# Full language-model tower layer in hand-synchronised form: token field, recurrence and expert layer across five engines

A Trainium2 kernel in raw Bass, reviewed for correctness before it was run.

## The reference

~~~python
import numpy as np
import jax
import jax.numpy as jnp
def _softmax(x, axis=-1):
    return jax.nn.softmax(x, axis=axis)
def _gelu(x):
    return jax.nn.gelu(x, approximate=True)
def _silu(x):
    return jax.nn.silu(x)
def _sigmoid(x):
    return jax.nn.sigmoid(x)
def _layernorm(x, axis=-1, eps=1e-05):
    m = jnp.mean(x, axis=axis, keepdims=True)
    v = jnp.var(x, axis=axis, keepdims=True)
    return (x - m) / jnp.sqrt(v + eps)
def _scatter_add(tgt, idx, src, axis=0):
    return tgt.at[idx].add(src)
def _segment_sum(src, seg, n):
    return jax.ops.segment_sum(src, seg, n)
kernel_name = 'mk_lm_tower_d1_tok_ids256_r4_f9e41c'
def setup_inputs(seed: int=0):
    np.random.seed(seed)
    _w = jnp.asarray
    def _rec_inputs():
        import jax
        import jax.numpy as jnp
        _rk = jax.random.key(seed)
        x = jax.random.randint(jax.random.fold_in(_rk, 1), (16, 128), 0, 64, jnp.int32)
        fside_BS_continuous_positions = jax.random.uniform(jax.random.fold_in(_rk, 21), (16, 128), jnp.float32, 0.0, 0.999927)
        return (x, fside_BS_continuous_positions)
    x, fside_BS_continuous_positions = _rec_inputs()
    def _L0_tok_setup():
        import jax, jax.numpy as jnp
        import numpy as np
        N_SCALES = 4
        def _conv1d(x, w, b, pad):
            y = jax.lax.conv_general_dilated(x, w, window_strides=(1,), padding=[(pad, pad)], dimension_numbers=('NCH', 'OIH', 'NCH'))
            return y + b[None, :, None]
        key = jax.random.key(seed)
        ks = jax.random.split(key, 12)
        B, S, P, D = (8, 512, 512, 64)
        byte_sequence = jax.random.randint(ks[0], (B, S), 0, 64, dtype=jnp.int64)
        continuous_positions = jax.random.uniform(ks[1], (B, P), dtype=jnp.float32)
        emb = jax.random.normal(ks[2], (64, D), dtype=jnp.float32)
        locality_shapes = jax.random.normal(ks[3], (64, 4), dtype=jnp.float32)
        w1 = jax.random.normal(ks[4], (128, 64, 7), dtype=jnp.float32) * 0.02
        b1 = jnp.zeros((128,), dtype=jnp.float32)
        w2 = jax.random.normal(ks[5], (64, 128, 5), dtype=jnp.float32) * 0.02
        b2 = jnp.zeros((64,), dtype=jnp.float32)
        w3 = jax.random.normal(ks[6], (1, 64, 3), dtype=jnp.float32) * 0.02
        b3 = jnp.zeros((1,), dtype=jnp.float32)
        multiscale_widths = jnp.array([0.01, 0.02, 0.05, 0.1], dtype=jnp.float32)
        scale_weights = jnp.ones((4,), dtype=jnp.float32)
        return {'byte_sequence': byte_sequence, 'continuous_positions': continuous_positions, 'emb': emb, 'locality_shapes': locality_shapes, 'w1': w1, 'b1': b1, 'w2': w2, 'b2': b2, 'w3': w3, 'b3': b3, 'multiscale_widths': multiscale_widths, 'scale_weights': scale_weights}
    _L0_tok_all = _L0_tok_setup()
    _L0_tok_in = {k: v for k, v in _L0_tok_all.items() if k in ('emb', 'locality_shapes', 'w1', 'b1', 'w2', 'b2', 'w3', 'b3', 'multiscale_widths', 'scale_weights')}
    del _L0_tok_all
    def _L0_attn_setup():
        import jax, jax.numpy as jnp
        import numpy as np
        import math
        key = jax.random.key(seed)
        ks = jax.random.split(key, 7)
        d_input, d_state, d_output = (64, 64, 64)
        B_, S_ = (8, 1024)
        x = jax.random.normal(ks[0], (B_, S_, d_input), dtype=jnp.float32)
        log_lambda_real = jax.random.normal(ks[1], (d_state,), dtype=jnp.float32)
        lambda_imag = jax.random.normal(ks[2], (d_state,), dtype=jnp.float32)
        dt = jnp.clip(0.01 + jax.random.normal(ks[3], (d_state,), dtype=jnp.float32) * 0.01, 0.005, 0.1)
        log_dt = jnp.log(dt)
        B = jax.random.normal(ks[4], (d_state, d_input), dtype=jnp.float32) / d_state ** 0.5
        C_real = jax.random.normal(ks[5], (d_output, d_state), dtype=jnp.float32) / d_state ** 0.5
        C_imag = jax.random.normal(ks[6], (d_output, d_state), dtype=jnp.float32) / d_state ** 0.5
        return {'x': x, 'log_lambda_real': log_lambda_real, 'lambda_imag': lambda_imag, 'log_dt': log_dt, 'B': B, 'C_real': C_real, 'C_imag': C_imag}
    _L0_attn_all = _L0_attn_setup()
    _L0_attn_in = {k: v for k, v in _L0_attn_all.items() if k in ('log_lambda_real', 'lambda_imag', 'log_dt', 'B', 'C_real', 'C_imag')}
    del _L0_attn_all
    def _L0_ffn_setup():
        import jax, jax.numpy as jnp
        import numpy as np
        C = 64
        HID = 256
        E = 8
        TEMP = 1.0
        key = jax.random.key(seed)
        ks = jax.random.split(key, 7)
        x = jax.random.normal(ks[0], (8, 4096, C), dtype=jnp.float32)
        W1 = jax.random.normal(ks[1], (C, HID), dtype=jnp.float32) * 0.02
        b1 = jnp.zeros((HID,), dtype=jnp.float32)
        Wg = jax.random.normal(ks[2], (HID, E), dtype=jnp.float32) * 0.02
        bg = jnp.zeros((E,), dtype=jnp.float32)
        Wd = jax.random.normal(ks[3], (E, HID, C), dtype=jnp.float32) * 0.02
        bd = jnp.zeros((E, C), dtype=jnp.float32)
        return {'x': x, 'W1': W1, 'b1': b1, 'Wg': Wg, 'bg': bg, 'Wd': Wd, 'bd': bd}
    _L0_ffn_all = _L0_ffn_setup()
    _L0_ffn_in = {k: v for k, v in _L0_ffn_all.items() if k in ('W1', 'b1', 'Wg', 'bg', 'Wd', 'bd')}
    del _L0_ffn_all
    return {'x': x, 'fside_BS_continuous_positions': fside_BS_continuous_positions, 'L0_tok_emb': _L0_tok_in['emb'], 'L0_tok_locality_shapes': _L0_tok_in['locality_shapes'], 'L0_tok_w1': _L0_tok_in['w1'], 'L0_tok_b1': _L0_tok_in['b1'], 'L0_tok_w2': _L0_tok_in['w2'], 'L0_tok_b2': _L0_tok_in['b2'], 'L0_tok_w3': _L0_tok_in['w3'], 'L0_tok_b3': _L0_tok_in['b3'], 'L0_tok_multiscale_widths': _L0_tok_in['multiscale_widths'], 'L0_tok_scale_weights': _L0_tok_in['scale_weights'], 'L0_attn_log_lambda_real': _L0_attn_in['log_lambda_real'], 'L0_attn_lambda_imag': _L0_attn_in['lambda_imag'], 'L0_attn_log_dt': _L0_attn_in['log_dt'], 'L0_attn_B': _L0_attn_in['B'], 'L0_attn_C_real': _L0_attn_in['C_real'], 'L0_attn_C_imag': _L0_attn_in['C_imag'], 'L0_ffn_W1': _L0_ffn_in['W1'], 'L0_ffn_b1': _L0_ffn_in['b1'], 'L0_ffn_Wg': _L0_ffn_in['Wg'], 'L0_ffn_bg': _L0_ffn_in['bg'], 'L0_ffn_Wd': _L0_ffn_in['Wd'], 'L0_ffn_bd': _L0_ffn_in['bd']}
def reference(x, fside_BS_continuous_positions, L0_tok_emb, L0_tok_locality_shapes, L0_tok_w1, L0_tok_b1, L0_tok_w2, L0_tok_b2, L0_tok_w3, L0_tok_b3, L0_tok_multiscale_widths, L0_tok_scale_weights, L0_attn_log_lambda_real, L0_attn_lambda_imag, L0_attn_log_dt, L0_attn_B, L0_attn_C_real, L0_attn_C_imag, L0_ffn_W1, L0_ffn_b1, L0_ffn_Wg, L0_ffn_bg, L0_ffn_Wd, L0_ffn_bd):
    import jax
    import jax.numpy as jnp
    def _L0_tok_ref(byte_sequence, continuous_positions, emb, locality_shapes, w1, b1, w2, b2, w3, b3, multiscale_widths, scale_weights):
        import jax, jax.numpy as jnp
        import numpy as np
        N_SCALES = 4
        def _conv1d(x, w, b, pad):
            y = jax.lax.conv_general_dilated(x, w, window_strides=(1,), padding=[(pad, pad)], dimension_numbers=('NCH', 'OIH', 'NCH'))
            return y + b[None, :, None]
        B, S = byte_sequence.shape
        P = continuous_positions.shape[1]
        amps = emb[byte_sequence]
        onehot = jax.nn.one_hot(byte_sequence, 64, dtype=jnp.float32)
        onehot = jnp.transpose(onehot, (0, 2, 1))
        h = jax.nn.gelu(_conv1d(onehot, w1, b1, 3), approximate=False)
        h = jax.nn.gelu(_conv1d(h, w2, b2, 2), approximate=False)
        ctx = jax.nn.sigmoid(_conv1d(h, w3, b3, 1))[:, 0, :]
        amps = amps * ctx[:, :, None]
        lp = locality_shapes[byte_sequence]
        byte_pos = jnp.linspace(0.0, 1.0, S, dtype=jnp.float32)
        center = byte_pos[None, :] + lp[..., 0] * 0.05
        xd = continuous_positions[:, None, :] - center[..., None]
        amp_scale = jax.nn.sigmoid(lp[..., 2])
        phase = lp[..., 3] * jnp.pi
        abs_w = jnp.abs(lp[..., 1])
        TWO_PI = 2.0 * jnp.pi
        basis_total = jnp.zeros((B, S, P), dtype=jnp.float32)
        for s in range(N_SCALES):
            width = abs_w * multiscale_widths[s] + 1e-05
            z = xd / width[..., None]
            basis = jnp.exp(-0.5 * z * z) * jnp.cos(phase[..., None] + TWO_PI * z)
            basis_total = basis_total + basis * (amp_scale[..., None] * scale_weights[s] ** 2)
        semantic_field = jnp.einsum('bsp,bsd->bpd', basis_total, amps)
        return semantic_field
    def _L0_attn_ref(x, log_lambda_real, lambda_imag, log_dt, B, C_real, C_imag):
        import jax, jax.numpy as jnp
        import numpy as np
        import math
        batch, seq_len, _ = x.shape
        Lambda = -jnp.exp(log_lambda_real) + 1j * lambda_imag
        dt = jnp.clip(jnp.exp(log_dt), 0.005, 0.1)
        denom = 1.0 - 0.5 * dt * Lambda
        A_bar = (1.0 + 0.5 * dt * Lambda) / denom
        B_bar = (dt / denom)[:, None] * B
        u = jnp.matmul(x, B_bar.real.T) + 1j * jnp.matmul(x, B_bar.imag.T)
        A_poles = jnp.broadcast_to(A_bar[:, None], (A_bar.shape[0], seq_len))
        A_cp = jnp.cumprod(A_poles, axis=1)
        A_powers = jnp.concatenate([jnp.ones_like(A_cp[:, :1]), A_cp[:, :-1]], axis=1)
        n_fft = 2 ** math.ceil(math.log2(seq_len * 2 - 1))
        u_t = jnp.swapaxes(u, 1, 2)
        u_f = jnp.fft.fft(u_t, n=n_fft, axis=-1)
        A_f = jnp.fft.fft(A_powers, n=n_fft, axis=-1)
        h = jnp.fft.ifft(u_f * A_f[None], n=n_fft, axis=-1)[..., :seq_len]
        h = jnp.swapaxes(h, 1, 2)
        C_c = C_real + 1j * C_imag
        return jnp.matmul(h, C_c.T).real
    def _L0_ffn_ref(x, W1, b1, Wg, bg, Wd, bd):
        import jax, jax.numpy as jnp
        import numpy as np
        C = 64
        HID = 256
        E = 8
        TEMP = 1.0
        orig_shape = x.shape
        xf = x.reshape(-1, orig_shape[-1])
        H = jax.nn.gelu(xf @ W1 + b1, approximate=False)
        probs = jax.nn.softmax((H @ Wg + bg) / TEMP, axis=-1)
        assign = jnp.argmax(probs, axis=-1)
        out = jnp.zeros_like(xf)
        for e in range(Wd.shape[0]):
            y = H @ Wd[e] + bd[e]
            sel = (assign == e)[:, None]
            out = out + jnp.where(sel, probs[:, e:e + 1] * y, 0.0)
        return out.reshape(orig_shape)
    h = _L0_tok_ref(x, fside_BS_continuous_positions, L0_tok_emb, L0_tok_locality_shapes, L0_tok_w1, L0_tok_b1, L0_tok_w2, L0_tok_b2, L0_tok_w3, L0_tok_b3, L0_tok_multiscale_widths, L0_tok_scale_weights)
    h = h + _L0_attn_ref(_layernorm(h, axis=-1), L0_attn_log_lambda_real, L0_attn_lambda_imag, L0_attn_log_dt, L0_attn_B, L0_attn_C_real, L0_attn_C_imag)
    h = h + _L0_ffn_ref(_layernorm(h, axis=-1), L0_ffn_W1, L0_ffn_b1, L0_ffn_Wg, L0_ffn_bg, L0_ffn_Wd, L0_ffn_bd)
    return h
_drawn_inputs = setup_inputs
def setup_inputs(seed=0):
    import zlib
    import numpy as np
    out = dict(_drawn_inputs(seed))
    spreads = {'L0_tok_b1': (0.0, 0.8),
     'L0_tok_b2': (0.0, 0.8),
     'L0_tok_scale_weights': (1.0, 0.2),
     'L0_ffn_b1': (0.0, 0.8),
     'L0_ffn_bg': (0.0, 0.533),
     'L0_ffn_bd': (0.0, 0.778)}
    factors = {'L0_tok_w1': 8.0,
     'L0_tok_w2': 8.0,
     'L0_tok_w3': 8.0,
     'L0_ffn_W1': 8.0,
     'L0_ffn_Wg': 8.0,
     'L0_ffn_Wd': 8.0}
    for name, (base, spread) in spreads.items():
        noise = np.random.default_rng([zlib.crc32(name.encode()), seed]).standard_normal(out[name].shape)
        drawn = base * np.exp(spread * noise) if base else spread * noise
        out[name] = jnp.asarray(drawn.astype(out[name].dtype))
    for name, factor in factors.items():
        out[name] = (out[name] * factor).astype(out[name].dtype)
    return out
~~~

## The kernel

A first version; none has passed the check yet.

The kernel computes the whole layer in one program: three convolutions and a wave-basis token field, a diagonal complex recurrence with layernorm, and a top-1 mixture of eight experts. Sixteen sequences go through as four groups of four in a software pipeline over the five engines, each hand-over carried by its own counting semaphore. The complex recurrence is rotated into a real decay, so that one scan per group serves the real and imaginary halves. One-hot products use three-part bf16 splits to keep fp32 accuracy, and dead SBUF and PSUM regions are used again for later stages.

~~~python
from contextlib import ExitStack
import concourse.bass as bass
import numpy as np
from concourse import mybir
ALU = mybir.AluOpType
ACT = mybir.ActivationFunctionType
F32 = mybir.dt.float32
BF16 = mybir.dt.bfloat16
I32 = mybir.dt.int32
P = 128
NB = 16
G = 4
GB = NB // G
T = GB * P
D = 64
V = 64
NL = 4
NS = 4
C1 = 128
K1, K2, K3 = 7, 5, 3
HID = 256
KH = HID // P
NE = 8
PADX = P + 6
PADH = P + 4
TURN = 2.0 ** 26
TURN_MASK = 0x3FFFFFC
PI_BELOW = 3.1415925
EPS = 1e-5
ROUND = 1.5 * 2.0 ** 23
STEPS = G + 4
FINISHED = (tuple(range(G - 2)), tuple(range(G - 2, G)))
def on(g):
    return 0 <= g < G
def columns(*parts):
    at, out = 0, {}
    for name, width in parts:
        out[name] = slice(at, at + width)
        at += width
    return out, at
SMALL, NSMALL = columns(
    ("shift", P + 2), ("half0", 1), ("half1", 1), ("value", 1), ("place", 1), ("emb", D + NL),
    ("b1", 1), ("b2", 1), ("b3", 1), ("widths", NS), ("weights", NS),
    ("log_re", 1), ("im", 1), ("log_dt", 1), ("w3", 2 * K3), ("ffn_b1", KH), ("bg", NE))
STATE, NSTATE = columns(("B", P), ("C_re", D), ("C_im", D), ("W1", HID), ("Wg", KH * NE))
def repeat(ap, axis, n):
    ap = ap.unsqueeze(axis)
    shape = list(ap.shape)
    shape[axis] = n
    return ap.broadcast_to(shape)
def tower(nc, x, positions, small, w1, w2, state, wd, bd, out):
    ctx = ExitStack()
    with ctx:
        def sb(name, shape, dt=F32):
            return ctx.enter_context(nc.sbuf_tensor(name, shape, dt))
        def sem(name):
            return ctx.enter_context(nc.semaphore(name))
        pair = [ctx.enter_context(nc.psum_tensor(f"pair{i}", [P, 2, T], F32)) for i in range(2)]
        bank = [pair[i // 2][:, i % 2, :] for i in range(4)]
        bank += [ctx.enter_context(nc.psum_tensor(f"bank{i}", [P, T], F32))[:, :] for i in range(4, 6)]
        chain_bank, logit_bank = bank[4], bank[5]
        hid_pair = ctx.enter_context(nc.psum_tensor("hid_pair", [P, 2, T], F32))
        bank += [hid_pair[:, i, :] for i in range(2)]
        sm = sb("sm", [P, NSMALL])
        w1_sb = sb("w1_sb", [P, 4, C1])
        w2_sb = sb("w2_sb", [P, K2, D])
        st_sb = sb("st_sb", [P, NSTATE])
        wd_sb = sb("wd_sb", [P, KH, NE * D])
        bd_sb = sb("bd_sb", [96, NE * D])
        posb = sb("posb", [P, NB, P])
        bytes_pad = sb("bytes_pad", [P, NB, PADX], I32)
        def col(name):
            return sm[:, SMALL[name]]
        identity = sm[:, SMALL["shift"].start + 1:SMALL["shift"].start + 1 + P]
        def shift(k):
            return sm[:, SMALL["shift"].start + k:SMALL["shift"].start + k + P]
        B_dup = st_sb[:, STATE["B"]]
        C_re = st_sb[:, STATE["C_re"]]
        W1 = st_sb[:, STATE["W1"]]
        Wg = st_sb[:, STATE["Wg"]].rearrange("p (k e) -> p k e", k=KH)
        onehot = sb("onehot", [P, NB, PADX], BF16)
        embp = [sb(f"embp{i}", [V, D + NL], BF16) for i in range(3)]
        embr = [sb(f"embr{i}", [V, D + NL]) for i in range(2)]
        w1p = [sb(f"w1p{i}", [P, 4, C1], BF16) for i in range(3)]
        w1r = [sb(f"w1r{i}", [P, 4, C1]) for i in range(2)]
        bdp = sb("bdp", [96, NE * D], BF16)
        bdh = [sb(f"bdh{i}", [96, NE * D], BF16) for i in range(2)]
        bdr = [sb(f"bdr{i}", [96, NE * D]) for i in range(2)]
        ones = sb("ones", [96, P], BF16)
        tok = sb("tok", [P, NB, D + NL])
        h1 = sb("h1", [P, NB, PADH])
        h2 = sb("h2", [P, G // 2, GB, P])
        taps = sb("taps", [P, NB, K3])
        neg_b3 = sb("neg_b3", [P, 1])
        ctx_exp = sb("ctx_exp", [P, NB])
        amp_exp = sb("amp_exp", [P, NB])
        amp_tmp = sb("amp_tmp", [P, 3, NB])
        gain = sb("gain", [P, NB])
        amps = sb("amps", [P, NB, D])
        center = sb("center", [P, NB])
        absw = sb("absw", [P, NB])
        inv_width = sb("inv_width", [P, G, NS, GB])
        width = sb("width", [P, G, NS, GB])
        phase_tmp = sb("phase_tmp", [P, 3, NB])
        phase = sb("phase", [P, G, NS, GB])
        scale_w = sb("scale_w", [P, NS])
        dist = sb("dist", [P, NB, P])
        picked = posb[:, 0:8, :].rearrange("p b t -> p (b t)").rearrange("p (g b d) -> p g b d", g=G, b=GB)
        wave = sb("wave", [P, G, NS * T])
        angle = sb("angle", [P, G, NS * T], I32)
        bell = sb("bell", [P, G, NS * T])
        basis = sb("basis", [P, G, T])
        neg_pi = sb("neg_pi", [P, 1])
        minus_half = sb("minus_half", [P, NB])
        zero_one = sb("zero_one", [P, 1])
        h_a = sb("h_a", [P, G, GB, D])
        h_b = sb("h_b", [P, G, GB, D])
        stats = sb("stats", [P, 2, G, GB, 6])
        mean_var = sb("mean_var", [P, 2, G, GB, 2])
        var_eps = sb("var_eps", [P, 2, G, GB])
        rstd = sb("rstd", [P, 2, G, GB])
        turned = wave[:, :, 0:2 * T].rearrange("p g (r t) -> p g r t", r=2)
        drive = wave[:, :, 2 * T:3 * T]
        modes = wave[:, :, 3 * T:4 * T]
        spent = angle[:, :, :].bitcast(F32)
        W = GB * D
        def spent_rows(k):
            return spent[:, :, k * W:(k + 1) * W].rearrange("p g (b d) -> p g b d", b=GB)
        cent, normed = [spent_rows(0), spent_rows(1)], [spent_rows(2), spent_rows(3)]
        xT, x2T = (spent[:, :, k * W:(k + 1) * W].rearrange("p g (b t) -> p g b t", b=2) for k in (4, 5))
        scaled, result = spent_rows(6), spent_rows(7)
        H = bell[:, :, 0:KH * T].rearrange("p g (k t) -> p g k t", k=KH)
        neg_C_im = sb("neg_C_im", [P, D])
        spar = sb("spar", [P, 32])
        powers = sb("powers", [P, 2, P + 1])
        ptmp = sb("ptmp", [P, 4, P])
        drive_tab = sb("drive_tab", [P, P])
        turn_tab = sb("turn_tab", [P, 2, P])
        decay = sb("decay", [P, GB, P])
        logits = sb("logits", [P, G, GB, NE])
        top = sb("top", [P, G, GB])
        below = sb("below", [P, G, GB, NE])
        chosen = sb("chosen", [P, G, GB, NE], I32)
        expl = sb("expl", [P, G, GB, NE])
        denom = sb("denom", [P, G, GB])
        prob = sb("prob", [P, G, GB])
        ld = {n: sem(f"ld_{n}") for n in ("x", "pos", "small", "w1", "w2", "state", "wd", "bd")}
        stored = sem("stored")
        dve_chain, pool_chain = sem("dve_chain"), sem("pool_chain")
        s_pad = sem("s_pad")
        s_cst = sem("s_cst")
        s_emb_split = sem("s_emb_split")
        s_onehot = sem("s_onehot")
        s_w1_split = sem("s_w1_split")
        s_bd_split = sem("s_bd_split")
        s_emb_mm, s_tok = sem("s_emb_mm"), sem("s_tok")
        s_conv1, s_h1 = sem("s_conv1"), sem("s_h1")
        s_conv2, s_h2 = sem("s_conv2"), sem("s_h2")
        s_taps_mm, s_taps = sem("s_taps_mm"), sem("s_taps")
        s_ctx_mm, s_ctx = sem("s_ctx_mm"), sem("s_ctx")
        s_amp_exp, s_negb3 = sem("s_amp_exp"), sem("s_negb3")
        s_gain, s_amps = sem("s_gain"), sem("s_amps")
        s_z, s_angle = sem("s_z"), sem("s_angle")
        s_square, s_bell, s_cos = sem("s_square"), sem("s_bell"), sem("s_cos")
        s_prod, s_basis = sem("s_prod"), sem("s_basis")
        s_sexp, s_spar_neg = sem("s_sexp"), sem("s_spar_neg")
        s_tables = sem("s_tables")
        s_field, s_ha = sem("s_field"), sem("s_ha")
        s_mv = [sem("s_mv0"), sem("s_mv1")]
        s_rstd = [sem("s_rstd0"), sem("s_rstd1")]
        s_normed = [sem("s_normed0"), sem("s_normed1")]
        s_turn = [sem("s_turn0"), sem("s_turn1")]
        s_xT = [sem("s_xT0"), sem("s_xT1")]
        s_v, s_drive = sem("s_v"), sem("s_drive")
        s_turned = sem("s_turned")
        s_y, s_hb = sem("s_y"), sem("s_hb")
        s_hid, s_H = sem("s_hid"), sem("s_H")
        s_logit, s_lread, s_below = sem("s_logit"), sem("s_lread"), sem("s_below")
        s_expl, s_prob = sem("s_expl"), sem("s_prob")
        s_exp_mm, s_pick = sem("s_exp_mm"), sem("s_pick")
        s_result = sem("s_result")
        block = ctx.enter_context(nc.Block())
        @block.sync
        def _(sp):
            sp.dma_start(sm[:, :], small).then_inc(ld["small"], 16)
            sp.wait_ge(s_pad, 1)
            for half in range(2):
                rows = slice(half * V, half * V + V)
                sp.dma_start(bytes_pad[rows, :, 3 - half:3 - half + P],
                             repeat(x, 0, V)).then_inc(ld["x"], 16)
            sp.dma_start(w1_sb[:, :, :], w1).then_inc(ld["w1"], 16)
            sp.dma_start(posb[:, :, :],
                         repeat(positions, 0, P)).then_inc(ld["pos"], 16)
            sp.dma_start(w2_sb[:, :, :], w2).then_inc(ld["w2"], 16)
            sp.dma_start(st_sb[:, :], state).then_inc(ld["state"], 16)
            sp.dma_start(bd_sb[:, :], bd).then_inc(ld["bd"], 16)
            sp.dma_start(wd_sb[:, :, :], wd).then_inc(ld["wd"], 16)
            for g in range(G):
                sp.wait_ge(s_result, g + 1)
                sp.dma_start(out[g * GB:(g + 1) * GB].rearrange("b p d -> p b d"),
                             result[:, g]).then_inc(stored, 16)
            sp.wait_ge(stored, 16 * G)
        @block.gpsimd
        def _(pool):
            count = [0]
            def link(ins):
                count[0] += 1
                ins.then_inc(pool_chain, 1)
                pool.wait_ge(pool_chain, count[0])
            pool.memset(bytes_pad[:, :, :], -1).then_inc(s_pad, 1)
            pool.memset(neg_pi[:, :], -PI_BELOW)
            pool.memset(h1[:, :, 0:2], 0.0)
            pool.memset(h1[:, :, 2 + P:], 0.0)
            pool.memset(ones[:, :], 1.0).then_inc(s_cst, 1)
            pool.wait_ge(ld["w1"], 16)
            link(pool.tensor_copy(w1p[0][:], w1_sb[:]))
            link(pool.tensor_tensor(w1r[0][:], w1_sb[:], w1p[0][:], ALU.subtract))
            link(pool.tensor_copy(w1p[1][:], w1r[0][:]))
            link(pool.tensor_tensor(w1r[1][:], w1r[0][:], w1p[1][:], ALU.subtract))
            pool.tensor_copy(w1p[2][:], w1r[1][:]).then_inc(s_w1_split, 1)
            link(pool.memset(minus_half[:, :], -0.5))
            slot = iter(range(32))
            def new():
                k = next(slot)
                return spar[:, k:k + 1]
            lam, dt = new(), new()
            pool.wait_ge(s_sexp, 2)
            dtc, hr, hi = new(), new(), new()
            link(pool.tensor_scalar(dtc, dt, 0.005, 0.1, ALU.max, ALU.min))
            link(pool.tensor_tensor(hr, dtc, lam, ALU.mult))
            link(pool.tensor_scalar(hr, hr, -0.5, None, ALU.mult))
            link(pool.tensor_tensor(hi, dtc, col("im"), ALU.mult))
            link(pool.tensor_scalar(hi, hi, 0.5, None, ALU.mult))
            low, high, hi2, d2, n2, inv = new(), new(), new(), new(), new(), new()
            link(pool.tensor_scalar(low, hr, -1.0, 1.0, ALU.mult, ALU.add))
            link(pool.tensor_scalar(high, hr, 1.0, None, ALU.add))
            link(pool.tensor_tensor(hi2, hi, hi, ALU.mult))
            link(pool.tensor_tensor(d2, low, low, ALU.mult))
            link(pool.tensor_tensor(d2, d2, hi2, ALU.add))
            link(pool.tensor_tensor(n2, high, high, ALU.mult))
            link(pool.tensor_tensor(n2, n2, hi2, ALU.add))
            link(pool.tensor_tensor(inv, d2, minus_half[:, 0:1], ALU.pow))
            link(pool.tensor_tensor(inv, inv, inv, ALU.mult))
            rho2, rho, irho, zero = new(), new(), new(), new()
            link(pool.tensor_tensor(rho2, n2, inv, ALU.mult))
            link(pool.tensor_scalar(zero, rho2, 1e-30, None, ALU.is_lt))
            link(pool.tensor_scalar(rho, rho2, 1e-30, None, ALU.max))
            link(pool.tensor_tensor(irho, rho, minus_half[:, 0:1], ALU.pow))
            link(pool.tensor_tensor(rho, rho2, irho, ALU.mult))
            link(pool.tensor_tensor(irho, irho, inv, ALU.mult))
            keep, c1, s1 = new(), new(), new()
            link(pool.tensor_scalar(keep, zero, -1.0, 1.0, ALU.mult, ALU.add))
            link(pool.tensor_tensor(irho, irho, keep, ALU.mult))
            link(pool.tensor_tensor(c1, low, high, ALU.mult))
            link(pool.tensor_tensor(c1, c1, hi2, ALU.subtract))
            link(pool.tensor_tensor(c1, c1, irho, ALU.mult))
            link(pool.tensor_tensor(powers[:, 0, 1:2], c1, zero, ALU.add))
            link(pool.tensor_scalar(s1, hi, 2.0, None, ALU.mult))
            link(pool.tensor_tensor(powers[:, 1, 1:2], s1, irho, ALU.mult))
            link(pool.memset(powers[:, 0, 0:1], 1.0))
            link(pool.memset(powers[:, 1, 0:1], 0.0))
            m = 1
            while m < P:
                c, s = powers[:, 0, m:m + 1], powers[:, 1, m:m + 1]
                link(pool.tensor_scalar(ptmp[:, 0:2, 0:m], powers[:, :, 1:m + 1], c, None, ALU.mult))
                link(pool.tensor_scalar(ptmp[:, 2:4, 0:m], powers[:, :, 1:m + 1], s, None, ALU.mult))
                link(pool.tensor_tensor(powers[:, 0, m + 1:2 * m + 1], ptmp[:, 0, 0:m], ptmp[:, 3, 0:m],
                                        ALU.subtract))
                link(pool.tensor_tensor(powers[:, 1, m + 1:2 * m + 1], ptmp[:, 1, 0:m], ptmp[:, 2, 0:m],
                                        ALU.add))
                m *= 2
            b_re, b_im, mix_c, mix_s, t0 = new(), new(), new(), new(), new()
            link(pool.tensor_tensor(t0, dtc, inv, ALU.mult))
            link(pool.tensor_tensor(b_re, t0, low, ALU.mult))
            link(pool.tensor_tensor(b_im, t0, hi, ALU.mult))
            link(pool.tensor_tensor(mix_c, b_re, col("half0"), ALU.mult))
            link(pool.tensor_tensor(t0, b_im, col("half1"), ALU.mult))
            link(pool.tensor_tensor(mix_c, mix_c, t0, ALU.add))
            link(pool.tensor_tensor(mix_s, b_im, col("half0"), ALU.mult))
            link(pool.tensor_tensor(t0, b_re, col("half1"), ALU.mult))
            link(pool.tensor_tensor(mix_s, mix_s, t0, ALU.subtract))
            cos_t, sin_t = powers[:, 0, 0:P], powers[:, 1, 0:P]
            link(pool.tensor_scalar(ptmp[:, 0, :], cos_t, mix_c, None, ALU.mult))
            link(pool.tensor_scalar(ptmp[:, 1, :], sin_t, mix_s, None, ALU.mult))
            link(pool.tensor_tensor(drive_tab[:, :], ptmp[:, 0, :], ptmp[:, 1, :], ALU.add))
            link(pool.tensor_scalar(ptmp[:, 0, :], cos_t, col("half0"), None, ALU.mult))
            link(pool.tensor_scalar(ptmp[:, 1, :], sin_t, col("half1"), None, ALU.mult))
            link(pool.tensor_tensor(turn_tab[:, 0, :], ptmp[:, 0, :], ptmp[:, 1, :], ALU.subtract))
            link(pool.tensor_scalar(ptmp[:, 2, :], sin_t, col("half0"), None, ALU.mult))
            link(pool.tensor_scalar(ptmp[:, 3, :], cos_t, col("half1"), None, ALU.mult))
            link(pool.tensor_tensor(turn_tab[:, 1, :], ptmp[:, 2, :], ptmp[:, 3, :], ALU.add))
            link(pool.memset(decay[:, :, :], 1.0))
            link(pool.tensor_scalar(decay[:, :, :], decay[:, :, :], rho, None, ALU.mult))
            link(pool.memset(decay[:, :, 0:1], 0.0))
            pool.wait_ge(ld["state"], 16)
            pool.tensor_scalar(neg_C_im[:, :], st_sb[:, STATE["C_im"]], -1.0, None, ALU.mult).then_inc(s_tables, 1)
            pool.wait_ge(ld["bd"], 16)
            link(pool.tensor_copy(bdh[0][:], bd_sb[:]))
            link(pool.tensor_tensor(bdr[0][:], bd_sb[:], bdh[0][:], ALU.subtract))
            link(pool.tensor_copy(bdh[1][:], bdr[0][:]))
            link(pool.tensor_tensor(bdr[1][:], bdr[0][:], bdh[1][:], ALU.subtract))
            link(pool.tensor_copy(bdp[0:32, :], bdh[0][0:32, :]))
            link(pool.tensor_copy(bdp[32:64, :], bdh[1][32:64, :]))
            link(pool.tensor_copy(bdp[64:96, :], bdr[1][64:96, :]))
            pool.wait_ge(s_z, 1)
            pool.memset(picked[:, :, :, :], 0.0).then_inc(s_bd_split, 1)
            for g in range(G):
                b = slice(g * GB, (g + 1) * GB)
                pool.wait_ge(s_gain, 1)
                pool.tensor_tensor(amps[:, b, :], tok[:, b, 0:D],
                                   repeat(gain[:, b], 2, D), ALU.mult).then_inc(s_amps, 1)
            def sum_scales(g):
                pool.wait_ge(s_prod, NS * (g + 1))
                w = bell[:, g, :].rearrange("p (s t) -> p s t", s=NS)
                link(pool.tensor_tensor(w[:, 0:2, :], w[:, 0:2, :], w[:, 2:4, :], ALU.add))
                pool.tensor_tensor(basis[:, g, :], w[:, 0, :], w[:, 1, :], ALU.add).then_inc(s_basis, 1)
            def inv_std(n, g):
                pool.wait_ge(s_mv[n], g + 1)
                link(pool.tensor_scalar(var_eps[:, n, g, :], mean_var[:, n, g, :, 1], EPS, None, ALU.add))
                pool.tensor_tensor(rstd[:, n, g, :], var_eps[:, n, g, :], minus_half[:, 0:GB],
                                   ALU.pow).then_inc(s_rstd[n], 1)
            def finish(g):
                if g == 0:
                    pool.wait_ge(s_prob, 1)
                pool.wait_ge(s_pick, 2 * (g + 1))
                link(pool.tensor_tensor(
                    scaled[:, g].rearrange("p (b h) d -> p b h d", h=2),
                    picked[:, g].rearrange("p (b h) d -> p b h d", h=2),
                    repeat(prob[:, g].rearrange("p (h b) -> p b h", h=2), 3, D), ALU.mult))
                pool.tensor_tensor(result[:, g], scaled[:, g], h_b[:, g], ALU.add).then_inc(s_result, 1)
            for i in range(STEPS):
                if on(i - 1):
                    inv_std(0, i - 1)
                if on(i - 2):
                    inv_std(1, i - 2)
                if on(i):
                    sum_scales(i)
                if i >= G + 2:
                    for g in FINISHED[i - G - 2]:
                        finish(g)
        @block.scalar
        def _(act):
            act.wait_ge(ld["small"], 16)
            act.activation(spar[:, 0:1], col("log_re"), ACT.Exp).then_inc(s_sexp, 1)
            act.activation(spar[:, 1:2], col("log_dt"), ACT.Exp).then_inc(s_sexp, 1)
            act.activation(neg_b3[:, :], col("b3"), ACT.Copy, scale=-1.0).then_inc(s_negb3, 1)
            for g in range(G):
                act.wait_ge(s_emb_mm, g + 1)
                act.copy(tok[:, g * GB:(g + 1) * GB, :],
                         bank[4 + g][:, 0:GB * (D + NL)].rearrange("p (b c) -> p b c", b=GB)).then_inc(s_tok, 1)
            act.wait_ge(s_tok, G)
            act.activation(amp_exp[:, :], tok[:, :, D + 2], ACT.Exp, scale=-1.0).then_inc(s_amp_exp, 1)
            act.wait_ge(s_cst, 1)
            for g in range(G):
                act.wait_ge(s_conv1, g + 1)
                act.activation(h1[:, g * GB:(g + 1) * GB, 2:2 + P],
                               bank[g].rearrange("p (b s) -> p b s", b=GB), ACT.Gelu,
                               bias=col("b1")).then_inc(s_h1, 1)
            for g in range(G):
                act.wait_ge(s_z, g + 1)
                act.activation(bell[:, g, :], wave[:, g, :], ACT.Square).then_inc(s_square, 1)
                act.wait_ge(s_square, g + 1)
                act.activation(bell[:, g, :], bell[:, g, :], ACT.Exp, scale=-0.5).then_inc(s_bell, 1)
            for q in range(G // 2):
                act.wait_ge(s_conv2, q + 1)
                act.activation(h2[:, q, :, :].rearrange("p b s -> p (b s)"), bank[2 * q], ACT.Gelu,
                               bias=col("b2")).then_inc(s_h2, 1)
            act.wait_ge(s_ctx_mm, 1)
            act.wait_ge(s_negb3, 1)
            act.activation(ctx_exp[:, :], bank[3][:, 0:NB], ACT.Exp, bias=neg_b3[:, 0:1],
                           scale=-1.0).then_inc(s_ctx, 1)
            def cosine(g):
                act.wait_ge(s_angle, g + 1)
                act.wait_ge(s_bell, g + 1)
                act.activation(wave[:, g, :], angle[:, g, :], ACT.Sin, bias=neg_pi[:, 0:1],
                               scale=2.0 * PI_BELOW / TURN).then_inc(s_cos, 1)
            def field_out(g):
                act.wait_ge(s_field, g + 1)
                act.copy(h_a[:, g, :, :].rearrange("p b d -> p (b d)"), bank[g][:, 0:GB * D]).then_inc(s_ha, 1)
            def transposed_out(n, g):
                act.wait_ge(s_turn[n], g + 1)
                src = (chain_bank, bank[6])[n]
                act.copy((xT, x2T)[n][:, g].rearrange("p b t -> p (b t)"), src[:, 0:2 * P]).then_inc(s_xT[n], 1)
            def hidden(g):
                act.wait_ge(s_hid, g + 1)
                for k in range(KH):
                    act.activation(H[:, g, k, :].rearrange("p (h t) -> p h t", h=2),
                                   hid_pair[:, :, k * 2 * P:(k + 1) * 2 * P], ACT.Gelu,
                                   bias=sm[:, SMALL["ffn_b1"].start + k:SMALL["ffn_b1"].start + k + 1]).then_inc(s_H, 1)
            cosine(0)
            cosine(1)
            for i in range(STEPS - 2):
                if on(i - 1):
                    transposed_out(0, i - 1)
                if on(i - 2):
                    transposed_out(1, i - 2)
                    hidden(i - 2)
                if on(i):
                    field_out(i)
                if on(i + 2):
                    cosine(i + 2)
            act.wait_ge(s_below, G)
            act.activation(expl[:, :, :, :], below[:, :, :, :], ACT.Exp).then_inc(s_expl, 1)
        @block.vector
        def _(dve):
            count = [0]
            def link(ins):
                count[0] += 1
                ins.then_inc(dve_chain, 1)
                dve.wait_ge(dve_chain, count[0])
            dve.wait_ge(ld["small"], 16)
            table = sm[0:V, SMALL["emb"]]
            link(dve.tensor_copy(embp[0][:], table))
            link(dve.tensor_tensor(embr[0][:], table, embp[0][:], ALU.subtract))
            link(dve.tensor_copy(embp[1][:], embr[0][:]))
            link(dve.tensor_tensor(embr[1][:], embr[0][:], embp[1][:], ALU.subtract))
            dve.tensor_copy(embp[2][:], embr[1][:]).then_inc(s_emb_split, 1)
            link(dve.tensor_tensor(scale_w[:, :], col("weights"), col("weights"), ALU.mult))
            dve.wait_ge(ld["x"], 32)
            dve.tensor_scalar(onehot[:, :, :], bytes_pad[:, :, :], col("value"), None,
                              ALU.is_equal).then_inc(s_onehot, 1)
            dve.wait_ge(s_tok, G)
            lp = [tok[:, :, D + k] for k in range(NL)]
            dve.tensor_scalar(center[:, :], lp[0], 0.05, col("place"), ALU.mult, ALU.add)
            link(dve.scalar_tensor_tensor(out=absw[:, :], in0=lp[1], scalar=-1.0, in1=lp[1], op0=ALU.mult, op1=ALU.max))
            for s in range(NS):
                c = SMALL["widths"].start + s
                ins = dve.tensor_scalar(width[:, :, s, :], absw[:, :].rearrange("p (g b) -> p g b", g=G),
                                        sm[:, c:c + 1], 1e-5, ALU.mult, ALU.add)
            link(ins)
            link(dve.reciprocal(inv_width[:, :, :, :], width[:, :, :, :]))
            dve.wait_ge(ld["pos"], 16)
            link(dve.tensor_tensor(dist[:, :, :], posb[:, :, :], repeat(center[:, :], 2, P),
                                   ALU.subtract))
            for g in range(G):
                zs = wave[:, g, :].rearrange("p (s b t) -> p s b t", s=NS, b=GB)
                dve.tensor_tensor(
                    wave[:, g, :].rearrange("p (s t) -> p s t", s=NS),
                    repeat(dist[:, g * GB:(g + 1) * GB, :].rearrange("p b t -> p (b t)"), 1, NS),
                    repeat(inv_width[:, g, :, :].rearrange("p s b -> p (s b)"), 2, P),
                    ALU.mult).then_inc(s_z, 1)
            link(dve.tensor_scalar(phase_tmp[:, 0, :], lp[3], 0.5, ROUND, ALU.mult, ALU.add))
            link(dve.tensor_scalar(phase_tmp[:, 1, :], phase_tmp[:, 0, :], -ROUND, None, ALU.add))
            link(dve.scalar_tensor_tensor(out=phase_tmp[:, 2, :], in0=lp[3], scalar=0.5, in1=phase_tmp[:, 1, :],
                                          op0=ALU.mult, op1=ALU.subtract))
            link(dve.tensor_scalar(phase[:, :, :, :],
                                   repeat(phase_tmp[:, 2, :].rearrange("p (g b) -> p g b", g=G), 2, NS),
                                   0.75, TURN, ALU.add, ALU.mult))
            for g in range(G):
                dve.wait_ge(s_z, g + 1)
                link(dve.scalar_tensor_tensor(
                    out=angle[:, g, :].rearrange("p (s t) -> p s t", t=P),
                    in0=wave[:, g, :].rearrange("p (s t) -> p s t", t=P), scalar=TURN,
                    in1=repeat(phase[:, g, :, :].rearrange("p s b -> p (s b)"), 2, P),
                    op0=ALU.mult, op1=ALU.add))
                dve.tensor_scalar(angle[:, g, :], angle[:, g, :], TURN_MASK, None,
                                  ALU.bitwise_and).then_inc(s_angle, 1)
            dve.wait_ge(s_taps_mm, 1)
            dve.tensor_copy(taps[:, :, :].rearrange("p b k -> p (b k)"), bank[1][:, 0:NB * K3]).then_inc(s_taps, 1)
            dve.wait_ge(s_amp_exp, 1)
            link(dve.tensor_scalar(amp_tmp[:, 0, :], amp_exp[:, :], 1.0, None, ALU.add))
            dve.wait_ge(s_ctx, 1)
            link(dve.scalar_tensor_tensor(
                out=amp_tmp[:, 1, :].rearrange("p (q r b) -> p q r b", q=2, r=2)[:, 0],
                in0=ctx_exp[:, 0:8].rearrange("p (b r) -> p r b", r=2), scalar=1.0,
                in1=amp_tmp[:, 0, 0:8].rearrange("p (r b) -> p r b", r=2), op0=ALU.add, op1=ALU.mult))
            link(dve.scalar_tensor_tensor(
                out=amp_tmp[:, 1, :].rearrange("p (q r b) -> p q r b", q=2, r=2)[:, 1],
                in0=ctx_exp[:, 8:16].rearrange("p (b r) -> p r b", r=2), scalar=1.0,
                in1=amp_tmp[:, 0, 8:16].rearrange("p (r b) -> p r b", r=2), op0=ALU.add, op1=ALU.mult))
            dve.reciprocal(gain[:, :], amp_tmp[:, 1, :]).then_inc(s_gain, 1)
            def product(g):
                dve.wait_ge(s_cos, g + 1)
                for s in range(NS):
                    part = slice(s * T, (s + 1) * T)
                    dve.scalar_tensor_tensor(out=bell[:, g, part], in0=bell[:, g, part],
                                             scalar=scale_w[:, s:s + 1], in1=wave[:, g, part],
                                             op0=ALU.mult, op1=ALU.mult).then_inc(s_prod, 1)
            def norm(n, g, src):
                for b in range(GB):
                    ins = dve.bn_stats(stats[:, n, g, b, :], src[:, g, b, :])
                link(ins)
                for b in range(GB):
                    ins = dve.bn_aggr(mean_var[:, n, g, b, :], stats[:, n, g, b, :])
                ins.then_inc(s_mv[n], 1)
                dve.wait_ge(s_mv[n], g + 1)
                link(dve.tensor_tensor(cent[n][:, g], src[:, g, :, :],
                                       repeat(mean_var[:, n, g, :, 0], 2, D), ALU.subtract))
                dve.wait_ge(s_rstd[n], g + 1)
                dve.tensor_tensor(normed[n][:, g], cent[n][:, g],
                                  repeat(rstd[:, n, g, :], 2, D), ALU.mult).then_inc(s_normed[n], 1)
            def norm_a(g):
                dve.wait_ge(s_ha, g + 1)
                norm(0, g, h_a)
            def recurrence(g):
                if g == 0:
                    dve.wait_ge(s_tables, 1)
                dve.wait_ge(s_v, 2 * (g + 1))
                dve.tensor_tensor(drive[:, g, :].rearrange("p (b t) -> p b t", b=GB),
                                  chain_bank.rearrange("p (b t) -> p b t", b=GB),
                                  repeat(drive_tab[:, :], 1, GB), ALU.mult).then_inc(s_drive, 1)
                dve.wait_ge(s_drive, g + 1)
                link(dve.tensor_tensor_scan(modes[:, g, :], decay[:, :, :].rearrange("p b t -> p (b t)"),
                                            drive[:, g, :], 0.0, ALU.mult, ALU.add))
                for r in range(2):
                    ins = dve.tensor_tensor(turned[:, g, r, :].rearrange("p (b t) -> p b t", b=GB),
                                            modes[:, g, :].rearrange("p (b t) -> p b t", b=GB),
                                            repeat(turn_tab[:, r, :], 1, GB), ALU.mult)
                ins.then_inc(s_turned, 1)
            def residual(g):
                dve.wait_ge(s_y, g + 1)
                dve.tensor_tensor(h_b[:, g, :, :].rearrange("p b d -> p (b d)"),
                                  h_a[:, g, :, :].rearrange("p b d -> p (b d)"),
                                  chain_bank[:, 0:GB * D], ALU.add).then_inc(s_hb, 1)
            def norm_b(g):
                dve.wait_ge(s_hb, g + 1)
                norm(1, g, h_b)
            def route(g):
                dve.wait_ge(s_logit, g + 1)
                dve.tensor_tensor(logits[:, g, :, :], logit_bank[:, 0:GB * NE].rearrange("p (b e) -> p b e", b=GB),
                                  repeat(col("bg"), 1, GB), ALU.add).then_inc(s_lread, 1)
                dve.wait_ge(s_lread, g + 1)
                link(dve.tensor_reduce(top[:, g, :], logits[:, g, :, :], mybir.AxisListType.X, ALU.max))
                dve.tensor_tensor(below[:, g, :, :], logits[:, g, :, :],
                                  repeat(top[:, g, :], 2, NE), ALU.subtract).then_inc(s_below, 1)
                dve.wait_ge(s_below, g + 1)
                link(dve.tensor_scalar(chosen[:, g, :, :], below[:, g, :, :], 0.0, None, ALU.is_ge))
            def pick(g, h):
                if g == 0 and h == 0:
                    dve.wait_ge(s_bd_split, 1)
                dve.wait_ge(s_exp_mm, 2 * g + h + 1)
                for e in reversed(range(NE)):
                    ins = dve.copy_predicated(
                        picked[:, g, :, :].rearrange("p (b h) d -> p h b d", h=2)[:, h],
                        repeat(chosen[:, g, 2 * h:2 * h + 2, e], 2, D),
                        pair[h][:, :, e * D:(e + 1) * D])
                    if e:
                        link(ins)
                ins.then_inc(s_pick, 1)
            for i in range(STEPS):
                if on(i - 1):
                    norm_a(i - 1)
                if on(i - 3):
                    route(i - 3)
                if i == G + 2:
                    dve.wait_ge(s_expl, 1)
                    link(dve.tensor_reduce(denom[:, :, :].rearrange("p g b -> p (g b)"),
                                           expl[:, :, :, :].rearrange("p g b e -> p (g b) e"),
                                           mybir.AxisListType.X, ALU.add))
                    dve.reciprocal(prob[:, :, :], denom[:, :, :]).then_inc(s_prob, 1)
                if on(i - 1):
                    recurrence(i - 1)
                if on(i - 2):
                    norm_b(i - 2)
                if on(i - 4):
                    pick(i - 4, 0)
                if on(i):
                    product(i)
                if on(i - 1):
                    residual(i - 1)
                if on(i - 4):
                    pick(i - 4, 1)
        @block.tensor
        def _(pe):
            pe.wait_ge(s_emb_split, 1)
            pe.wait_ge(s_onehot, 1)
            for g in range(G):
                for b in range(GB):
                    for part in range(3):
                        mm = pe.matmul(bank[4 + g][:, b * (D + NL):(b + 1) * (D + NL)],
                                       onehot[0:V, g * GB + b, 3:3 + P], embp[part][:, :],
                                       start=(part == 0), stop=(part == 2))
                mm.then_inc(s_emb_mm, 1)
            pe.wait_ge(s_w1_split, 1)
            for g in range(G):
                n = 0
                for part in range(3):
                    for j in range(4):
                        mm = pe.matmul(bank[g], w1p[part][:, j, :],
                                       onehot[:, g * GB:(g + 1) * GB, 2 * j:2 * j + P],
                                       start=(n == 0), stop=(n == 11))
                        n += 1
                mm.then_inc(s_conv1, 1)
            pe.wait_ge(ld["w2"], 16)
            for q in range(G // 2):
                for r in range(2):
                    g = 2 * q + r
                    pe.wait_ge(s_h1, g + 1)
                    for k in range(K2):
                        mm = pe.matmul(bank[2 * q][r * D:(r + 1) * D, :], w2_sb[:, k, :],
                                       h1[:, g * GB:(g + 1) * GB, k:k + P],
                                       start=(k == 0), stop=(k == K2 - 1))
                mm.then_inc(s_conv2, 1)
            for q in range(G // 2):
                pe.wait_ge(s_h2, q + 1)
                for b in range(GB):
                    c = (q * GB + b) * 2 * K3
                    mm = pe.matmul(bank[1][:, c:c + 2 * K3], h2[:, q, b, :], col("w3"), start=True, stop=True)
            mm.then_inc(s_taps_mm, 1)
            pe.wait_ge(s_taps, 1)
            for k in range(K3):
                mm = pe.matmul(bank[3][:, 0:NB], shift(k), taps[:, :, k],
                               start=(k == 0), stop=(k == K3 - 1))
            mm.then_inc(s_ctx_mm, 1)
            def field(g):
                pe.wait_ge(s_amps, g + 1)
                pe.wait_ge(s_basis, g + 1)
                for b in range(GB):
                    mm = pe.matmul(bank[g][:, b * D:(b + 1) * D], basis[:, g, b * P:(b + 1) * P],
                                   amps[:, g * GB + b, :], start=True, stop=True)
                mm.then_inc(s_field, 1)
            def turn(n, g):
                pe.wait_ge(s_normed[n], g + 1)
                if n == 0 and g:
                    pe.wait_ge(s_hb, g)
                if n == 1 and g:
                    pe.wait_ge(s_H, KH * g)
                for c in range(2):
                    mm = pe.transpose((chain_bank, bank[6])[n][:, c * P:(c + 1) * P],
                                      normed[n][:, g, 2 * c:2 * c + 2, :].rearrange("p b d -> p (b d)"), identity)
                mm.then_inc(s_turn[n], 1)
            def inputs_in(g):
                if g == 0:
                    pe.wait_ge(ld["state"], 16)
                pe.wait_ge(s_xT[0], g + 1)
                for h in range(2):
                    rows = slice(h * D, (h + 1) * D)
                    mm = pe.matmul(chain_bank[:, h * 2 * P:(h + 1) * 2 * P], B_dup[rows, :],
                                   xT[rows, g].rearrange("p b t -> p (b t)"), start=True, stop=True)
                    mm.then_inc(s_v, 1)
                    if h == 0:
                        pe.wait_ge(s_v, 2 * g + 1)
            def outputs(g):
                if g == 0:
                    pe.wait_ge(s_tables, 1)
                pe.wait_ge(s_turned, g + 1)
                for j in range(GB):
                    b = 2 * (j % 2) + j // 2
                    for r, c in ((0, C_re), (1, neg_C_im[:, :])):
                        mm = pe.matmul(chain_bank[:, b * D:(b + 1) * D], turned[:, g, r, j * P:(j + 1) * P], c,
                                       start=(r == 0), stop=(r == 1))
                mm.then_inc(s_y, 1)
            def hidden(g):
                pe.wait_ge(s_xT[1], g + 1)
                for k in range(KH):
                    for h in range(2):
                        rows = slice(h * D, (h + 1) * D)
                        mm = pe.matmul(hid_pair[:, h, k * 2 * P:(k + 1) * 2 * P], W1[rows, k * P:(k + 1) * P],
                                       x2T[rows, g].rearrange("p b t -> p (b t)"), start=True, stop=True)
                mm.then_inc(s_hid, 1)
            def gate(g):
                pe.wait_ge(s_H, KH * (g + 1))
                if g:
                    pe.wait_ge(s_lread, g)
                for j in range(GB):
                    for k in range(KH):
                        mm = pe.matmul(logit_bank[:, j * NE:(j + 1) * NE], H[:, g, k, j * P:(j + 1) * P], Wg[:, k, :],
                                       start=(k == 0), stop=(k == KH - 1))
                mm.then_inc(s_logit, 1)
            def experts(g, h):
                if g == 0 and h == 0:
                    pe.wait_ge(ld["wd"], 16)
                    pe.wait_ge(s_bd_split, 1)
                    pe.wait_ge(s_ha, G)
                if g:
                    pe.wait_ge(s_pick, 2 * (g - 1) + h + 1)
                for jj in range(2):
                    j = 2 * h + jj
                    for k in range(KH):
                        pe.matmul(pair[h][:, jj, :], H[:, g, k, j * P:(j + 1) * P], wd_sb[:, k, :],
                                  start=(k == 0), stop=False)
                    mm = pe.matmul(pair[h][:, jj, :], ones[:, :], bdp[:, :], start=False, stop=True)
                mm.then_inc(s_exp_mm, 1)
            for i in range(STEPS):
                if on(i - 1):
                    turn(0, i - 1)
                    inputs_in(i - 1)
                if on(i - 3):
                    gate(i - 3)
                if on(i - 4):
                    experts(i - 4, 0)
                if on(i - 1):
                    outputs(i - 1)
                if on(i - 2):
                    turn(1, i - 2)
                    hidden(i - 2)
                if on(i):
                    field(i)
                if on(i - 4):
                    experts(i - 4, 1)
def _pack(table, width, **parts):
    out = np.zeros((P, width), np.float32)
    for name, a in parts.items():
        out[0:a.shape[0], table[name]] = a.reshape(a.shape[0], -1)
    return out
def _rows(a):
    return np.broadcast_to(a.reshape(1, -1), (P, a.size))
def kernel(x, fside_BS_continuous_positions, L0_tok_emb, L0_tok_locality_shapes, L0_tok_w1, L0_tok_b1,
           L0_tok_w2, L0_tok_b2, L0_tok_w3, L0_tok_b3, L0_tok_multiscale_widths, L0_tok_scale_weights,
           L0_attn_log_lambda_real, L0_attn_lambda_imag, L0_attn_log_dt, L0_attn_B, L0_attn_C_real,
           L0_attn_C_imag, L0_ffn_W1, L0_ffn_b1, L0_ffn_Wg, L0_ffn_bg, L0_ffn_Wd, L0_ffn_bd):
    import concourse.bacc as bacc
    from concourse.bass_utils import run_bass_kernel_spmd
    a = {k: np.asarray(v) for k, v in locals().items() if k[0:3] in ("L0_", "fsi") or k == "x"}
    twice = lambda v: np.concatenate([v, v], axis=0)
    line = np.arange(P)
    shift = np.zeros((P, P + 2), np.float32)
    shift[line, line + 1] = 1
    w3 = a["L0_tok_w3"][0]
    w3_both = np.zeros((2, D, 2, K3), np.float32)
    w3_both[0, :, 0], w3_both[1, :, 1] = w3, w3
    small = _pack(
        SMALL, NSMALL, shift=shift,
        half0=(line < D).astype(np.float32)[:, None], half1=(line >= D).astype(np.float32)[:, None],
        value=(line % V).astype(np.float32)[:, None],
        place=(line.astype(np.float32) / np.float32(P - 1))[:, None],
        emb=np.concatenate([a["L0_tok_emb"], a["L0_tok_locality_shapes"]], axis=1),
        b1=a["L0_tok_b1"][:, None], b2=twice(a["L0_tok_b2"])[:, None], b3=_rows(a["L0_tok_b3"]),
        widths=_rows(a["L0_tok_multiscale_widths"]), weights=_rows(a["L0_tok_scale_weights"]),
        log_re=twice(a["L0_attn_log_lambda_real"])[:, None], im=twice(a["L0_attn_lambda_imag"])[:, None],
        log_dt=twice(a["L0_attn_log_dt"])[:, None], w3=w3_both.reshape(2 * D, 2 * K3),
        ffn_b1=a["L0_ffn_b1"].reshape(KH, P).T, bg=_rows(a["L0_ffn_bg"]))
    w1 = np.zeros((2, V, 4, C1), np.float32)
    for k in range(K1):
        w1[k % 2, :, k // 2, :] = a["L0_tok_w1"][:, :, k].T
    w2 = a["L0_tok_w2"].transpose(1, 2, 0)
    B = twice(a["L0_attn_B"].T)
    state = _pack(
        STATE, NSTATE, B=np.concatenate([B, B], axis=1), C_re=twice(a["L0_attn_C_real"].T),
        C_im=twice(a["L0_attn_C_imag"].T), W1=twice(a["L0_ffn_W1"]),
        Wg=a["L0_ffn_Wg"].reshape(KH, P, NE).transpose(1, 0, 2))
    wd = a["L0_ffn_Wd"].reshape(NE, KH, P, D).transpose(2, 1, 0, 3).reshape(P, KH, NE * D)
    bd = np.zeros((96, NE * D), np.float32)
    bd[0], bd[32], bd[64] = (a["L0_ffn_bd"].reshape(-1),) * 3
    arrays = {"x": a["x"], "positions": a["fside_BS_continuous_positions"], "small": small,
              "w1": w1.reshape(P, 4, C1), "w2": w2, "state": state, "wd": wd, "bd": bd}
    arrays = {k: np.ascontiguousarray(v) for k, v in arrays.items()}
    nc = bacc.Bacc("TRN2", target_bir_lowering=False, num_devices=1)
    ins = [nc.dram_tensor(n, v.shape, mybir.dt.from_np(v.dtype), kind="ExternalInput").ap()
           for n, v in arrays.items()]
    out = nc.dram_tensor("out", (NB, P, D), F32, kind="ExternalOutput").ap()
    tower(nc, *ins, out)
    r = run_bass_kernel_spmd(nc, [arrays], core_ids=[0])
    return r.results[0]["out"]
~~~

## The check

The check is the build for the chip, then a run in the instruction-level simulator with its race detector on. The run must end, and the outputs must be finite and agree with the reference within bounds. The ways it can end:

A. it passes
B. a data race: two accesses to the same memory (SBUF, PSUM or DRAM) that nothing orders, a PSUM bank conflict among them
C. a semaphore race: a wait that different increments can meet, or an increment or clear that is not ordered with a wait and can change what the wait sees
D. deadlock or hang: instructions wait on each other for ever, whether the build finds the cycle, the simulator stops, or the run times out
E. NaN or inf turns up in an output or on the way
F. wrong values: finite, but they differ from the reference by more than the check allows
G. a read of memory that was never written or still holds another tile's data, or an access out of bounds
H. the build refuses the kernel: no space, an operand or instruction that the hardware rules do not allow, or a check of the builder such as low-precision accumulation
I. the chip stops the program with an error

## The review, before the run

**Space.** `pair0`, `pair1`, `bank4`, `bank5` and `hid_pair` fill exactly eight PSUM banks. The SBUF tensors add up to about 205,300 bytes per partition, against about 208 KiB (212,992) usable.

**PSUM hand-overs.**
- `chain_bank` goes turn, ACT copy, inputs, DVE read, outputs, residual. The guards are `s_xT[0]`, `s_v` at `2 * (g + 1)`, `s_turned`, `s_y`, and `pe.wait_ge(s_hb, g)` before the next turn.
- `bank[6]` is rewritten only after `pe.wait_ge(s_H, KH * g)`, and `logit_bank` only after `s_lread`.
- The expert pairs wait for `s_ha` at G, then for `s_pick` at `2 * (g - 1) + h + 1`.
- `field(3)` overwrites `bank[3]` after ACT read it for `ctx_exp`. That order is transitive: `s_ctx`, `s_gain`, `s_amps`.
- The two K=64 products in `inputs_in` use different row tiles on one bank, which the Trainium skill's page "PSUM — Partial Sum Buffer" says collide. `pe.wait_ge(s_v, 2 * g + 1)` separates them.
- In `hidden` the two row tiles go to different banks. The halves of conv2 use different quadrants.

**SBUF reuse.**
- `picked` lies over `posb`. Its memset waits on `s_z`, whose first increment follows the linked `dist`, the last reader.
- `spent` lies over `angle`. `cent[0]` is written after `s_ha`, and ACT issues `field_out(g)` after `cosine(g)`.
- `drive`, `modes` and `turned` reuse `wave[:, g]` after `product(g)` on the same engine, with linked waits between.
- `H` reuses `bell[:, g]` after `sum_scales(g)`, ordered through `s_basis`, `s_field` and the rest of the chain.

**Same-engine order.** DVE and Pool chain dependent operations through `link`. ACT waits on its own `s_tok`, `s_negb3`, `s_square` and `s_bell`. No missing read-after-write wait was found.

**Counts and deadlock.** All eight steps were traced.
- At i=4 PE issues `experts(0,0)` before `outputs(3)`. It needs only `s_ha` 4, `s_bd_split` and `wd`, all available from earlier work.
- At i=5 `experts(1,0)` needs `s_pick` 1, from step 4.
- At i=6 `route(3)` brings `s_below` to 4. ACT then produces `s_expl` and DVE `s_prob`, and Pool runs `finish(0)` and `finish(1)`.
- No cycle appears. The shared `x` semaphore is awaited at 32 and `stored` at 64, both full totals.

**Layout.**
- Block j holds batch `2 * (j % 2) + j // 2`. `outputs`, `pick` and the `prob` rearrangement agree with it.
- The conv1 windows end at 6 + 128 = 134 = `PADX`. Lower rows carry tap 2j and upper rows tap 2j+1.
- `shift(k)` selects row s+k-1, so the padding is correct.
- The context order `(b r)` is put back into batch order before `gain`.

**Initialisation.** Both `h1` pads, every column of `bytes_pad`, all 96 rows of `bdp`, and `picked` are written before use. Each PSUM column read has been written.

**Numerics.**
- The rotation, `drive_tab`, `turn_tab` and the reset through `decay[:, :, 0:1]` match the convolution in the reference.
- The phase offset 0.75 minus half a turn gives a cosine, and the sine argument stays within ±3.1415925.
- `angle` leaves int32 range once |z| passes about 31. The Gaussian there is exactly zero in fp32 and any masked integer is finite, so the product is zero.
- Reversed predicated copies make the first expert win a tie, as argmax does.

**Least trusted place.** The z computation gives `tensor_tensor` an output and in0 of [128, 4, 512] but an in1 of [128, 16, 128]. The 2,048 elements per partition agree in order, so the values are right, but a builder that insists on equal shapes would refuse it. conv1 and conv2 likewise pair a flat output with a two-level moving operand. The integer immediate of `bitwise_and` and Pool's `pow` also depend on builder and simulator support.

A 0.56, B 0.09, C 0.03, D 0.03, E 0.03, F 0.08, G 0.03, H 0.13, I 0.02

Forecast: A

## The result

The version passed the check.

## Why

The version passed, so the build accepted every operand and the simulator found no race, no stall and outputs in bounds. No variant with a part left out was run. Each "slip" below is argued from the code and marked not run.

**One PSUM bank with six uses per group.** `chain_bank` takes the transposes, the drive products and the output products. In between, ACT copies it and DVE reads it twice. The hand-overs are `s_xT[0]`, then `pe.wait_ge(s_turned, g + 1)`, then the residual. The loop closes with `if n == 0 and g:` followed by `pe.wait_ge(s_hb, g)`: turn g starts only after residual g-1 has read the bank. Without that wait, the order would rest on DVE's issue order, which puts `residual(g-1)` ahead of the `norm_a(g)` that raises `s_normed[0]`, and no longer on a count of that read (not run).

**Row tiles on one bank.** `inputs_in` issues two products on partitions 0-63 and 64-127 into one bank. After the first, `pe.wait_ge(s_v, 2 * g + 1)` holds the second. In `hidden` the same split needs no wait, because `hid_pair[:, h, ...]` puts each half in its own bank. Dropping the first wait would leave two row tiles free to write one bank together (not run).

**Expert banks.** `pair` holds the banks that `field` used. `pe.wait_ge(s_ha, G)` waits for all four ACT copies, and `pe.wait_ge(s_pick, 2 * (g - 1) + h + 1)` waits for the previous group's reader of the same half.

**Reuse of `posb`.** `picked` covers sequences 0 to 7 of `posb`. The memset follows `pool.wait_ge(s_z, 1)`. DVE reaches the first z product only after the linked `dist`, which reads all of `posb`. Waiting on `ld["pos"]` instead would let zeros replace positions before they were read (not run).

**Reuse of `wave`, `angle` and `bell`.** Each group owns its slice. The route `s_prod`, `s_basis`, `s_field`, `s_ha` runs from the last product of group g to `norm_a(g)`, and `recurrence(g)` follows it on DVE. `product(g)` itself waits for `s_cos`, so `angle[:, g]` is dead by then. `H` comes later still, behind `s_hid`.

**Order of the engines' trips.** In step i, PE places `experts(i - 4, 0)` before `field(i)`, and DVE places `pick(i - 4, 0)` before `product(i)`. With four groups no step has both `experts` and `field`. If PE issued `experts(i - 4, 0)` after `field(i)`, at i=4 nothing would block, since `field(4)` does not exist. With more groups, DVE would wait in the pick while PE waited in `field` for that step's product (not run).

**Block order.** The transpose packs two sequences, so block j holds sequence `2 * (j % 2) + j // 2`. `outputs` uses that formula, `pick` uses `(b h) d -> p h b d`, and `finish` uses `(h b) -> p b h`. One plain index among them would swap the two middle sequences of each group (not run).

**Phase.** The offset 0.75 turn, less the half turn in `neg_pi`, makes the sine a cosine. The mask keeps the argument inside ±`PI_BELOW`. Beyond |z| of about 31 the integer can overflow, but exp(-0.5·z²) is already zero in fp32.

**Operand shapes.** The z product gives [128, 4, 512] against [128, 16, 128]. The build took it.

The pass does not show how near the outputs came to the bound, whether a tie between experts ever arose, or which waits are redundant.

## On a chip

A simulator pass does not show how close ScalarE's tables for `Gelu`, `Exp` and `Sin` come to the reference on silicon; the Trainium skill's page "ScalarE: Activation LUTs" says they are piecewise cubics with a per-function error budget, and reports measured errors of up to 165 ULP for exp on inputs in [1,2). How the chip converts the out-of-range `angle` values to int32, and how it evaluates Pool's `ALU.pow`, rests on nothing shown.

## The review in hindsight

The forecast was right. What decided it was walking each PSUM bank through all its users and tracing the pipeline steps of PE, DVE, ACT and Pool against the semaphore counts. The block permutation was also checked at `outputs`, `pick` and `prob` together, which closed one source of finite wrong values.

One argument could also have been made another way. For `wave` the review said the reuse comes "on the same engine, with linked waits between". Another explicit order is the longer route from `s_prod` through `s_basis`, `s_field` and `s_ha` to `norm_a(g)`. The conclusion holds.

For `angle`, a shorter proof was available than ACT's issue order: `product(g)` on DVE waits for `s_cos` before `norm_a(g)` writes there.

The place named as least trusted, the unequal shapes in the z product, was a fair doubt that reading alone could not close; the build settled it.

## What to carry to other kernels

When dead memory is given a second use, name the last reader and follow actual semaphore increments from it to the new writer; being on the same engine is a weaker argument than a counted chain. When matmuls contract over half the partitions, check that two row tiles do not write one bank and quadrant together: the Trainium skill's page "PSUM — Partial Sum Buffer" says this is a collision, and the kernel avoids it once by a wait and once by separate banks. When a transpose packs two sequences into one tile, write out the block order once and test every later index against it.
